# A change to a kernel

A Trainium2 kernel in Tile for eight cores. Each change is traced through the code before it is run; then its result is given, and at the end why.

## The inputs

From the reference program:

~~~python
kernel_name = 'mk_conv_preact_d1_conv_nchw64_01a86f'
~~~

The reference program's inputs, by name, type and shape, before any split over the cores:

~~~text
x: bfloat16 [2048, 64, 16, 16]
L0_conv_w_up: bfloat16 [64, 64, 4, 4]
L0_conv_b_up: bfloat16 [64]
L0_conv_w_left: bfloat16 [64, 64, 4, 4]
L0_conv_b_left: bfloat16 [64]
L0_conv_w_right: bfloat16 [64, 64, 4, 4]
L0_conv_b_right: bfloat16 [64]
~~~

## The kernel

This version passes the check below.

~~~python
import numpy as np
import concourse.bass as bass
from concourse import mybir
from concourse.libnrt import PhysicalAddress, logical_to_physical_core_id, get_dma_mask_from_physical
F32 = mybir.dt.float32
BF16 = mybir.dt.bfloat16
ACT = mybir.ActivationFunctionType
OP = mybir.AluOpType
ET = mybir.EngineType
N_ARMS = 128
ROUNDS = [2, 3, 3, 4, 5, 6, 6] + [8] * 14
OWN = 8
SMALL = 7
SLOTS = 4
STREAMS = 3
PF = 5
XBUFS = 7
WARM = {1: 3, 2: 8, 3: 5, 4: 5, 5: 5}
EARLY = (1, 2, 3, 4, 5)
ACT_STATS = 2
PER = sum(ROUNDS)
PER0 = sum(ROUNDS[:OWN])
assert 7 * PER + PER0 == 1024
TAPS = {
    "up": [(0, 0), (0, 1), (1, 1), (2, 1), (2, 2)],
    "left": [(1, 1), (2, 0), (2, 1), (2, 2), (3, 1)],
    "right": [(1, 1), (2, 1), (2, 2), (2, 3), (3, 3)],
}
CONVS = ["up", "left", "right"]
ORG = {"up": (0, 0), "left": (1, 0), "right": (1, 1)}
def out_mask():
    m = np.ones((16, 16), np.uint8)
    for i in range(9):
        m[i, 7 + i : 16] = 0
    for i in range(7):
        m[9 + i, 0 : i + 1] = 0
    m[0, 4:7] = 0
    m[1, 6:8] = 0
    for i, j in [(2, 8), (3, 9), (6, 12), (7, 13), (8, 14), (9, 14), (10, 14), (11, 15)]:
        m[i, j] = 0
    m[13:, 14:] = 0
    m[15, 13] = 0
    m[15, 7:9] = 0
    for i, j in [(13, 5), (14, 6), (8, 0), (9, 1), (7, 0), (3, 0)]:
        m[i, j] = 0
    m[0:3, 0:2] = 0
    m[0, 2] = 0
    return m
WRAPS = [
    (108, 120, [(13, -11, 2), (37, 37, 4)]),
    (139, 127, [(74, 74, 2)]),
    (23, 239, [(234, -198, 2), (20, 20, 4)]),
    (21, 249, [(247, -209, 2), (17, 17, 4)]),
    (82, 298, [(176, -256, 2)]),
    (73, 301, [(194, -262, 2)]),
]
def input_shard_spec():
    return {}
def view(ap, off, dims):
    return bass.AP(ap.tensor, ap.offset + off, [ap.ap[0], *dims])
class Arm:
    def __init__(self, arm):
        self.rank = arm.logical % 8
        base = arm.logical - self.rank
        phys = [logical_to_physical_core_id(base + q, arm.node_id_4) for q in range(8)]
        masks = [get_dma_mask_from_physical(phys[q], phys[0]) for q in range(8)]
        root = PhysicalAddress.from_phys(phys[0], node_id=arm.node_id_4)
        self.to_root = dict(pid=root.pnc, routing_id=root.rid, dma_engine_mask=masks[self.rank])
        self.incs = [bin(m).count("1") for m in masks]
def kernel(tc, ins, outs):
    nc = tc.nc
    x, out = ins["x"], outs[0]
    xv = x[:, :, :, :].rearrange("(j b) c h w -> (b c) j (h w)", b=2)
    ov = out[:, :, :, :].rearrange("(j b) c h w -> (b c) j (h w)", b=2)
    import ml_dtypes
    eye = nc.inline_tensor(np.eye(128, dtype=ml_dtypes.bfloat16), name="eye")
    mask = np.stack([out_mask()[ORG[n][0] :: 2, ORG[n][1] :: 2].flatten() for n in CONVS])
    mask = nc.inline_tensor(np.broadcast_to(mask[None], (128, 3, 64)).copy(), name="mask")
    R = len(ROUNDS)
    offs = [sum(ROUNDS[:k]) for k in range(R)]
    owns = [p if k < OWN else 0 for k, p in enumerate(ROUNDS)]
    def at(r, k, n=1):
        o = 7 * offs[k] + sum(owns[:k]) + (owns[k] + (r - 1) * ROUNDS[k] if r else 0)
        return slice(o, o + n * ROUNDS[k])
    with (
        tc.sbuf_pool(name="const", bufs=1) as cp,
        tc.sbuf_pool(name="xp", bufs=1) as xp,
        tc.sbuf_pool(name="recv", bufs=SLOTS) as rp,
        tc.sbuf_pool(name="small", bufs=4) as sp,
        tc.psum_pool(name="ps", bufs=2) as pp,
        tc.psum_pool(name="pst", bufs=1) as pt,
    ):
        scratch = rp.tile([128, 7 * 2048], BF16, name="recv")
        wsb = scratch[0:64, : 3 * 2048].rearrange("o (v f) -> o v f", v=3)
        bsb = cp.tile([128, 3, 2, 64], BF16, name="bsb")
        eyesb = cp.tile([128, 128], BF16, name="eyesb")
        msb = cp.tile([128, 3, 64], mybir.dt.uint8, name="msb")
        wl = cp.tile([128, 3, 5, 128], BF16, name="wl")
        ones = cp.tile([128, 512], BF16, name="ones")
        zeros = cp.tile([128, 512], BF16, name="zeros")
        warm = cp.tile([1, 1], F32, name="warm")
        eps = cp.tile([128, 1], F32, name="eps")
        ys = [cp.tile([128, 8, 18, 18], BF16, name=f"y{i}") for i in range(3)]
        xbuf = [xp.tile([128, 8, 256], BF16, name=f"xt{i}") for i in range(XBUFS)]
        xts = [cp.tile([128, P, 256], BF16, name=f"xs{k}") for k, P in enumerate(ROUNDS[:SMALL])]
        xts += [xbuf[i % XBUFS] for i in range(R - SMALL)]
        def load_w(eng, v):
            wd = ins["L0_conv_w_" + CONVS[v]][:, :, :, :].rearrange("o c h w -> o (c h w)")
            eng.dma_start(
                out=wsb[:, v].rearrange("o (b f) -> o b f", b=2),
                in_=bass.AP(wd.tensor, wd.offset, [wd.ap[0], [0, 2], wd.ap[1]]),
            )
        with tc.manual_schedule(engines={ET.SP}):
            for arm in tc.SwitchCoreId([ET.SP], n=N_ARMS):
                nc.sync.dma_start(out=xts[0][:], in_=xv[:, at(arm.logical % 8, 0)])
            nc.sync.dma_start(out=eyesb[:], in_=eye[:])
            load_w(nc.sync, 1)
            load_w(nc.sync, 0)
            for arm in tc.SwitchCoreId([ET.SP], n=N_ARMS):
                nc.sync.dma_start(out=xts[1][:], in_=xv[:, at(arm.logical % 8, 1)])
            load_w(nc.sync, 2)
            for arm in tc.SwitchCoreId([ET.SP], n=N_ARMS):
                r = arm.logical % 8
                for k in range(2, PF if r else OWN - 1):
                    nc.sync.dma_start(out=xts[k][:], in_=xv[:, at(r, k)])
        nc.gpsimd.dma_start(out=msb[:], in_=mask[:])
        nc.gpsimd.memset(bsb[:], 0.0)
        for v, n in enumerate(CONVS):
            bd = ins["L0_conv_b_" + n][:]
            nc.gpsimd.dma_start(out=bsb[0:1, v], in_=bass.AP(bd.tensor, bd.offset, [[0, 1], [0, 2], bd.ap[0]]))
        for y, j in [(ys[1], 0), (ys[2], 0), (ys[0], 2)]:
            nc.gpsimd.memset(view(y[:], j * 324, [[324, 8 - j], [17 * 18, 2], [1, 18]]), 0.0)
            nc.gpsimd.memset(view(y[:], j * 324, [[324, 8 - j], [18, 18], [17, 2]]), 0.0)
        def prepare():
            nc.vector.memset(zeros[:], 0.0)
            nc.vector.memset(ones[:], 1.0)
            nc.vector.memset(warm[:], 1.0)
            nc.vector.memset(eps[:], 1e-5)
            nc.scalar.activation(out=warm[:], in_=warm[:], func=ACT.Sqrt)
            nc.vector.memset(view(ys[0][:], 0, [[324, 2], [17 * 18, 2], [1, 18]]), 0.0)
            nc.vector.memset(wl[0:64, :, :, 64:128], 0.0)
            nc.vector.memset(view(ys[0][:], 0, [[324, 2], [18, 18], [17, 2]]), 0.0)
            nc.vector.memset(wl[64:128, :, :, 0:64], 0.0)
        def warmup(n):
            for _ in range(n):
                nc.tensor.matmul(heat[:], zeros[:, :128], zeros[:], start=True, stop=True)
        def weights(v):
            wps = pp.tile([128, 5, 64], BF16, name="wps", tag=f"cv{v}")
            for t, (a, b) in enumerate(TAPS[CONVS[v]]):
                src = view(wsb, v * 2048 + a * 4 + b, [[16, 128]])
                nc.tensor.transpose(wps[:, t], src, eyesb[0:64, 0:64])
            for p in (0, 64):
                half = (slice(p, p + 64), v, slice(None), slice(p, p + 64))
                if v < 2:
                    nc.scalar.copy(wl[half], wps[p : p + 64])
                else:
                    nc.vector.tensor_copy(wl[half], wps[p : p + 64])
        def stats(k):
            P, xt = ROUNDS[k], xts[k]
            if k == ACT_STATS:
                hs = sp.tile([128, 8, 2], F32, name="hs")
                junk = cp.tile([128, 256], BF16, name="junk")
                return hs, [
                    lambda j=j, i=i, func=func, scale=scale: nc.scalar.activation(
                        out=junk[:], in_=xt[:, j], func=func, scale=scale, accum_out=hs[:, j, i : i + 1]
                    )
                    for j in range(P)
                    for i, (func, scale) in enumerate([(ACT.Identity, 1 / 512), (ACT.Square, 512**-0.5)])
                ]
            st = sp.tile([128, 8, 2, 6], F32, name="st")
            return st, [lambda j=j: nc.vector.bn_stats(out=st[:, j, 0], in_=xt[:, j]) for j in range(P)]
        def moments(k, st):
            P = ROUNDS[k]
            mv = sp.tile([128, 8, 2], F32, name="mv")
            sd = sp.tile([128, 8], F32, name="sd")
            rstd = sp.tile([128, 8], F32, name="rstd")
            nmr = sp.tile([128, 8], F32, name="nmr")
            mean, var = mv[:, :P, 0], mv[:, :P, 1]
            sd, rstd, nmr = sd[:, :P], rstd[:, :P], nmr[:, :P]
            stt = nc.vector.scalar_tensor_tensor
            swap = [i ^ 1 for i in range(32)]
            if k == ACT_STATS:
                other = sp.tile([128, 8, 2], F32, name="other")
                before = [
                    lambda: nc.vector.stream_shuffle(out=other[:, :P], in_=st[:, :P], mask=swap),
                    lambda: nc.vector.tensor_tensor(out=mv[:, :P], in0=st[:, :P], in1=other[:, :P], op=OP.add),
                    lambda: stt(out=sd, in0=mean, scalar=-1.0, in1=mean, op0=OP.mult, op1=OP.mult),
                    lambda: nc.vector.tensor_tensor(out=sd, in0=var, in1=sd, op=OP.add),
                    lambda: nc.vector.tensor_scalar_max(out=var, in0=sd, scalar1=0.0),
                ]
            else:
                before = [
                    lambda: nc.vector.stream_shuffle(out=st[:, :P, 1], in_=st[:, :P, 0], mask=swap),
                    *(lambda j=j: nc.vector.bn_aggr(out=mv[:, j], in_=st[:, j]) for j in range(P)),
                ]
            sqrt = lambda: nc.scalar.activation(out=sd, in_=var, func=ACT.Sqrt, bias=eps[:])
            after = [
                lambda: nc.vector.reciprocal(rstd, sd),
                lambda: stt(out=nmr, in0=mean, scalar=-1.0, in1=rstd, op0=OP.mult, op1=OP.mult),
            ]
            return (rstd, nmr), before, sqrt, after
        def weave(one, two):
            for i in range(max(len(one), len(two))):
                for steps in (one, two):
                    if i < len(steps):
                        steps[i]()
        def normalize(k, rstd, nmr):
            P, xt, y = ROUNDS[k], xts[k], ys[k % 3]
            def one(j):
                y_j = y[:, j, 1:17, 1:17]
                x_j = xt[:, j].rearrange("p (h w) -> p h w", h=16)
                a, b = rstd[:, j : j + 1], nmr[:, j : j + 1]
                if k == 0:
                    nc.vector.tensor_scalar(out=y_j, in0=x_j, scalar1=a, scalar2=b, op0=OP.mult, op1=OP.add)
                else:
                    nc.scalar.activation(out=y_j, in_=x_j, func=ACT.Identity, bias=b, scale=a)
            return [lambda j=j: one(j) for j in range(P)]
        def wraps(k):
            P, y = ROUNDS[k], ys[k % 3]
            for i, (d, s, dims) in enumerate(WRAPS):
                copy = nc.vector.tensor_copy if k < 2 and i % 2 else nc.scalar.copy
                copy(
                    view(y[:], d, [[324, P], *([a, n] for a, _, n in dims)]),
                    view(y[:], s, [[324, P], *([b, n] for _, b, n in dims)]),
                )
        def convs(k):
            P, xt, y = ROUNDS[k], xts[k], ys[k % 3]
            pss = []
            for v, n in enumerate(CONVS):
                ps = pp.tile([128, 8, 8, 8], F32, name="cps", tag=f"cv{v}")
                pss.append(ps)
                r0, c0 = ORG[n]
                xo = view(xt[:], r0 * 16 + c0, [[256, P], [32, 8], [2, 8]])
                nc.tensor.matmul(ps[:, :P], eyesb[:], xo, start=True, stop=False)
                nc.tensor.matmul(
                    ps[:, :P], bsb[:, v].rearrange("a b o -> a (b o)"), ones[:, : P * 64], start=False, stop=False
                )
            for v, (n, ps) in enumerate(zip(CONVS, pss)):
                for t, (a, b) in enumerate(TAPS[n]):
                    rhs = view(y[:], a * 18 + b, [[324, P], [36, 8], [2, 8]])
                    nc.tensor.matmul(ps[:, :P], wl[:, v, t], rhs, start=False, stop=t == 4)
            return pss
        def adds(k, pss):
            P, xt = ROUNDS[k], xts[k]
            steps = []
            for v, n in enumerate(CONVS):
                r0, c0 = ORG[n]
                xo = view(xt[:], r0 * 16 + c0, [[256, P], [32, 8], [2, 8]])
                m = view(msb[:], v * 64, [[0, P], [8, 8], [1, 8]])
                steps.append(lambda xo=xo, m=m, ps=pss[v]: nc.vector.copy_predicated(xo, m, ps[:, :P]))
            return steps
        def exchange(k):
            P, xt, f = ROUNDS[k], xts[k], k + PF
            recv = rp.tile([128, 7 * 2048], BF16, name="recv")
            with tc.collective(
                replica_groups=[list(range(8))],
                shared_outs=[recv[:]],
                sems=2,
                alternate_barrier_sems=True,
                stream=f"s{k % STREAMS}",
            ) as cc:
                for arm in tc.SwitchCoreId([ET.Pool, ET.SP], n=N_ARMS):
                    me = Arm(arm)
                    r = me.rank
                    if r:
                        send = cc.remote_dma(
                            recv[:, (r - 1) * P * 256 : r * P * 256],
                            xt[:, :P].rearrange("p j f -> p (j f)"),
                            remote_sem=cc.sems[r // 4],
                            **me.to_root,
                        )
                        if f < R:
                            with tc.issue_after(send.ins):
                                nc.gpsimd.dma_start(out=xts[f][:, : ROUNDS[f]], in_=xv[:, at(r, f)])
                    else:
                        if OWN <= f < SMALL + XBUFS:
                            nc.gpsimd.memset(xts[f][:], 0.0)
                        cc.wait_entry_barrier(synchronizes=[recv[:]])
                        if k < OWN:
                            nc.sync.dma_start(out=ov[:, at(0, k)], in_=xt[:, :P])
                        if k == 0:
                            nc.sync.dma_start(out=xts[OWN - 1][:], in_=xv[:, at(0, OWN - 1)])
                        for sem, q, n in [(cc.sems[0], 1, 3), (cc.sems[1], 4, 4)]:
                            src = recv[:, (q - 1) * P * 256 : (q - 1 + n) * P * 256]
                            cc.wait_inc(sem, sum(me.incs[q : q + n]), acquire=[src])
                            nc.sync.dma_start(
                                out=ov[:, at(q, k, n)], in_=src.rearrange("p (j f) -> p j f", f=256)
                            )
        heat = pt.tile([128, 512], F32, name="heat")
        with tc.manual_schedule(engines={ET.PE, ET.DVE, ET.Activation}):
            prepare()
            warmup(8)
            st = {k: stats(k) for k in range(R)}
            mo = {}
            def bn(k):
                return st[k][1] if k < R else []
            def before(k):
                mo[k] = moments(k, st[k][0])
                return mo[k][1]
            weave(bn(0), [])
            weave(before(0), [])
            mo[0][2]()
            weights(1)
            weave(mo[0][3], [])
            warmup(1)
            weights(0)
            weave(normalize(0, *mo[0][0]), [])
            wraps(0)
            warmup(2)
            weights(2)
            warmup(2)
            weave(bn(1), [])
            add = adds(0, convs(0))
            weave(before(1), add)
            weave(bn(2)[:-1], [])
            mo[1][2]()
            weave(bn(2)[-1:], [])
            weave(mo[1][3], [])
            warmup(10)
            exchange(0)
            add = []
            for k in range(R):
                norm = normalize(k + 1, *mo[k + 1][0]) if k + 1 < R else []
                if k + 2 < R:
                    next_bn = bn(k + 3)
                    steps = before(k + 2)
                    _, _, sqrt, after = mo[k + 2]
                    if k == 0:
                        weave(steps, next_bn[:2])
                        weave(norm, [])
                        wraps(k + 1)
                        sqrt()
                        weave(next_bn[2:], [])
                        weave(after, [])
                    elif k in EARLY:
                        weave(steps, add)
                        weave(norm, [])
                        wraps(k + 1)
                        sqrt()
                        weave(next_bn[:1], [])
                        weave(after, next_bn[1:])
                    else:
                        n = len(next_bn) // 2
                        weave(steps, next_bn[:n])
                        weave(norm[:3], [])
                        sqrt()
                        weave(norm[3:], [])
                        wraps(k + 1)
                        weave(next_bn[n : n + 1], [])
                        weave(after, [])
                        weave(add, next_bn[n + 1 :])
                else:
                    weave(norm, [])
                    if norm:
                        wraps(k + 1)
                    weave(add, [])
                if k:
                    exchange(k)
                if k + 1 < R:
                    add = adds(k + 1, convs(k + 1))
                warmup(WARM.get(k + 1, 0))
~~~

## The check

Each version is built for the chip and then run in the instruction-level simulator with its race detector on. The run must end, and the outputs must be finite and agree with the reference within bounds. A version can fail by a data race, a semaphore race, a deadlock, NaN or inf, wrong values, a read of memory that it has not written, or a refusal by the build. The simulator fills memory that was never written with NaN and refuses most reads of bytes that still belong to an earlier tile. Tile gives a tile its slot at its first write; tiles of one tag take their slots in the order in which the code first writes them, while other ready work may be reordered; a deadlock over slots is found when the kernel is built.

## Change 1, to the kernel above

~~~diff
--- before.py
+++ after.py
@@ -17,7 +17,6 @@
 XBUFS = 7
 WARM = {1: 3, 2: 8, 3: 5, 4: 5, 5: 5}
 EARLY = (1, 2, 3, 4, 5)
-ACT_STATS = 2
 PER = sum(ROUNDS)
 PER0 = sum(ROUNDS[:OWN])
 assert 7 * PER + PER0 == 1024
@@ -27,6 +26,7 @@
     "right": [(1, 1), (2, 1), (2, 2), (2, 3), (3, 3)],
 }
 CONVS = ["up", "left", "right"]
+ORDER = (1, 0, 2)
 ORG = {"up": (0, 0), "left": (1, 0), "right": (1, 1)}
 def out_mask():
     m = np.ones((16, 16), np.uint8)
@@ -116,13 +116,10 @@
             nc.sync.dma_start(out=eyesb[:], in_=eye[:])
             load_w(nc.sync, 1)
             load_w(nc.sync, 0)
-            for arm in tc.SwitchCoreId([ET.SP], n=N_ARMS):
-                nc.sync.dma_start(out=xts[1][:], in_=xv[:, at(arm.logical % 8, 1)])
             load_w(nc.sync, 2)
             for arm in tc.SwitchCoreId([ET.SP], n=N_ARMS):
-                r = arm.logical % 8
-                for k in range(2, PF if r else OWN - 1):
-                    nc.sync.dma_start(out=xts[k][:], in_=xv[:, at(r, k)])
+                for k in range(1, PF):
+                    nc.sync.dma_start(out=xts[k][:], in_=xv[:, at(arm.logical % 8, k)])
         nc.gpsimd.dma_start(out=msb[:], in_=mask[:])
         nc.gpsimd.memset(bsb[:], 0.0)
         for v, n in enumerate(CONVS):
@@ -151,22 +148,12 @@
                 nc.tensor.transpose(wps[:, t], src, eyesb[0:64, 0:64])
             for p in (0, 64):
                 half = (slice(p, p + 64), v, slice(None), slice(p, p + 64))
-                if v < 2:
+                if v:
                     nc.scalar.copy(wl[half], wps[p : p + 64])
                 else:
                     nc.vector.tensor_copy(wl[half], wps[p : p + 64])
         def stats(k):
             P, xt = ROUNDS[k], xts[k]
-            if k == ACT_STATS:
-                hs = sp.tile([128, 8, 2], F32, name="hs")
-                junk = cp.tile([128, 256], BF16, name="junk")
-                return hs, [
-                    lambda j=j, i=i, func=func, scale=scale: nc.scalar.activation(
-                        out=junk[:], in_=xt[:, j], func=func, scale=scale, accum_out=hs[:, j, i : i + 1]
-                    )
-                    for j in range(P)
-                    for i, (func, scale) in enumerate([(ACT.Identity, 1 / 512), (ACT.Square, 512**-0.5)])
-                ]
             st = sp.tile([128, 8, 2, 6], F32, name="st")
             return st, [lambda j=j: nc.vector.bn_stats(out=st[:, j, 0], in_=xt[:, j]) for j in range(P)]
         def moments(k, st):
@@ -179,20 +166,10 @@
             sd, rstd, nmr = sd[:, :P], rstd[:, :P], nmr[:, :P]
             stt = nc.vector.scalar_tensor_tensor
             swap = [i ^ 1 for i in range(32)]
-            if k == ACT_STATS:
-                other = sp.tile([128, 8, 2], F32, name="other")
-                before = [
-                    lambda: nc.vector.stream_shuffle(out=other[:, :P], in_=st[:, :P], mask=swap),
-                    lambda: nc.vector.tensor_tensor(out=mv[:, :P], in0=st[:, :P], in1=other[:, :P], op=OP.add),
-                    lambda: stt(out=sd, in0=mean, scalar=-1.0, in1=mean, op0=OP.mult, op1=OP.mult),
-                    lambda: nc.vector.tensor_tensor(out=sd, in0=var, in1=sd, op=OP.add),
-                    lambda: nc.vector.tensor_scalar_max(out=var, in0=sd, scalar1=0.0),
-                ]
-            else:
-                before = [
-                    lambda: nc.vector.stream_shuffle(out=st[:, :P, 1], in_=st[:, :P, 0], mask=swap),
-                    *(lambda j=j: nc.vector.bn_aggr(out=mv[:, j], in_=st[:, j]) for j in range(P)),
-                ]
+            before = [
+                lambda: nc.vector.stream_shuffle(out=st[:, :P, 1], in_=st[:, :P, 0], mask=swap),
+                *(lambda j=j: nc.vector.bn_aggr(out=mv[:, j], in_=st[:, j]) for j in range(P)),
+            ]
             sqrt = lambda: nc.scalar.activation(out=sd, in_=var, func=ACT.Sqrt, bias=eps[:])
             after = [
                 lambda: nc.vector.reciprocal(rstd, sd),
@@ -210,7 +187,7 @@
                 y_j = y[:, j, 1:17, 1:17]
                 x_j = xt[:, j].rearrange("p (h w) -> p h w", h=16)
                 a, b = rstd[:, j : j + 1], nmr[:, j : j + 1]
-                if k == 0:
+                if k == 0 or (k, j) == (1, 0):
                     nc.vector.tensor_scalar(out=y_j, in0=x_j, scalar1=a, scalar2=b, op0=OP.mult, op1=OP.add)
                 else:
                     nc.scalar.activation(out=y_j, in_=x_j, func=ACT.Identity, bias=b, scale=a)
@@ -223,8 +200,8 @@
                     view(y[:], d, [[324, P], *([a, n] for a, _, n in dims)]),
                     view(y[:], s, [[324, P], *([b, n] for _, b, n in dims)]),
                 )
-        def convs(k):
-            P, xt, y = ROUNDS[k], xts[k], ys[k % 3]
+        def starts(k):
+            P, xt = ROUNDS[k], xts[k]
             pss = []
             for v, n in enumerate(CONVS):
                 ps = pp.tile([128, 8, 8, 8], F32, name="cps", tag=f"cv{v}")
@@ -235,16 +212,18 @@
                 nc.tensor.matmul(
                     ps[:, :P], bsb[:, v].rearrange("a b o -> a (b o)"), ones[:, : P * 64], start=False, stop=False
                 )
-            for v, (n, ps) in enumerate(zip(CONVS, pss)):
-                for t, (a, b) in enumerate(TAPS[n]):
+            return pss
+        def taps(k, pss):
+            P, y = ROUNDS[k], ys[k % 3]
+            for v in ORDER:
+                for t, (a, b) in enumerate(TAPS[CONVS[v]]):
                     rhs = view(y[:], a * 18 + b, [[324, P], [36, 8], [2, 8]])
-                    nc.tensor.matmul(ps[:, :P], wl[:, v, t], rhs, start=False, stop=t == 4)
-            return pss
+                    nc.tensor.matmul(pss[v][:, :P], wl[:, v, t], rhs, start=False, stop=t == 4)
         def adds(k, pss):
             P, xt = ROUNDS[k], xts[k]
             steps = []
-            for v, n in enumerate(CONVS):
-                r0, c0 = ORG[n]
+            for v in ORDER:
+                r0, c0 = ORG[CONVS[v]]
                 xo = view(xt[:], r0 * 16 + c0, [[256, P], [32, 8], [2, 8]])
                 m = view(msb[:], v * 64, [[0, P], [8, 8], [1, 8]])
                 steps.append(lambda xo=xo, m=m, ps=pss[v]: nc.vector.copy_predicated(xo, m, ps[:, :P]))
@@ -279,7 +258,8 @@
                         if k < OWN:
                             nc.sync.dma_start(out=ov[:, at(0, k)], in_=xt[:, :P])
                         if k == 0:
-                            nc.sync.dma_start(out=xts[OWN - 1][:], in_=xv[:, at(0, OWN - 1)])
+                            for f in range(PF, OWN):
+                                nc.sync.dma_start(out=xts[f][:], in_=xv[:, at(0, f)])
                         for sem, q, n in [(cc.sems[0], 1, 3), (cc.sems[1], 4, 4)]:
                             src = recv[:, (q - 1) * P * 256 : (q - 1 + n) * P * 256]
                             cc.wait_inc(sem, sum(me.incs[q : q + n]), acquire=[src])
@@ -306,16 +286,16 @@
             weights(0)
             weave(normalize(0, *mo[0][0]), [])
             wraps(0)
+            pss = starts(0)
             warmup(2)
             weights(2)
-            warmup(2)
+            taps(0, pss)
             weave(bn(1), [])
-            add = adds(0, convs(0))
-            weave(before(1), add)
-            weave(bn(2)[:-1], [])
+            weave(before(1), adds(0, pss))
             mo[1][2]()
-            weave(bn(2)[-1:], [])
+            weave(bn(2)[:1], [])
             weave(mo[1][3], [])
+            pss = starts(1)
             warmup(10)
             exchange(0)
             add = []
@@ -326,12 +306,13 @@
                     steps = before(k + 2)
                     _, _, sqrt, after = mo[k + 2]
                     if k == 0:
-                        weave(steps, next_bn[:2])
                         weave(norm, [])
+                        weave(bn(2)[1:], [])
+                        weave(steps, next_bn[:1])
                         wraps(k + 1)
                         sqrt()
-                        weave(next_bn[2:], [])
-                        weave(after, [])
+                        weave(next_bn[1:3], [])
+                        weave(after, next_bn[3:])
                     elif k in EARLY:
                         weave(steps, add)
                         weave(norm, [])
@@ -357,5 +338,8 @@
                 if k:
                     exchange(k)
                 if k + 1 < R:
-                    add = adds(k + 1, convs(k + 1))
+                    if k:
+                        pss = starts(k + 1)
+                    taps(k + 1, pss)
+                    add = adds(k + 1, pss)
                 warmup(WARM.get(k + 1, 0))
~~~

### Trace

1. The diff, hunk by hunk.
 - `ACT_STATS` goes; `ORDER = (1, 0, 2)` arrives.
 - SP loads: `xts[1]` moves behind `load_w(nc.sync, 2)`; every rank, 0 included, now loads rounds 1 to 4 (rank 0 loaded up to 6).
 - `weights`: the copy into `wl` runs on Activation for v = 1, 2 and on DVE for v = 0.
 - `stats` and `moments`: round 2 uses `bn_stats`/`bn_aggr`; `hs`, `junk`, `other` go.
 - `normalize`: item (1, 0) moves to DVE.
 - `convs` splits into `starts` (residual and bias matmuls, tags `cv0..cv2`) and `taps` in `ORDER`; `adds` follows `ORDER`.
 - `exchange`, rank 0, k = 0: one load of `xts[7]` becomes a loop `for f in range(PF, OWN)` over `xts[5..7]`.
 - Prologue and k = 0 loop body: new interleaving of `starts(0)`, `weights(2)`, `taps(0)`, `bn(2)`, `starts(1)`.
 - Loop end: `starts(k + 1)` only if k, then `taps`.

2. SP loads. At PF = 5, `range(1, PF)` gives 1, 2, 3, 4, written into the separate tiles `xs1..xs4` with P = 3, 3, 4, 5. `at(r, k)` gives `ROUNDS[k]` columns, so the shapes match. Rounds 5 and 6 on rank 0 now depend on the exchange hunk (step 7).

3. PSUM slots. Do the open groups of `starts(0)` starve `weights(2)`? First writes per tag: cv1 has wps(1), cps0, cps1; cv0 has wps(0), cps0, cps1; cv2 has cps0, wps(2), cps1. With `bufs=2`, wps(2) takes the second slot of cv2 while cps0 is open. cps1 on cv2 takes the slot of wps(2), which is free once the Activation copies into `wl` have read it; the last reader of cps0 is the `copy_predicated` of `adds(0, pss)`. Those need `taps(0, pss)`, which PE issues before `starts(1)`. Then cps2 takes the slot of cps0. No cycle.
 Does anything between the start and the taps clear the has_written bits of cps0? The transposes go to wps, and `warmup` to `heat`, both in other banks. The Trainium skill's PSUM page limits the clear to the bank of the output, so the accumulation survives.

4. Operands of `starts(0)`: `xts[0]` and `eyesb` come by SP DMA, `bsb` by Pool memset and DMA, `ones` by `prepare()`. All are written earlier in the code under those names. `starts(1)` reads `xts[1]` before `adds(1)` alters it, as the residual requires. In the loop, `starts` runs for k = 1 to 19, giving rounds 2 to 20; rounds 0 and 1 are done in the prologue. Each round gets starts once and taps once.

5. Engine order. Round 2 statistics: `bn(2)[:1]` in the prologue and `bn(2)[1:]` at k = 0 cover j = 0, 1, 2 before `weave(steps, next_bn[:1])` runs the shuffle. `bn(3)` has 4 steps, split as [:1], [1:3], [3:]: all covered before `before(3)` at k = 1. Rounds 2 and 3 share tag `st` with 4 slots; st0 to st3 fit, and st4 follows the last read of st0.
 DVE normalisation of (1, 0) writes `y[:, 0, 1:17, 1:17]` of `ys[1]` from SBUF with pointer scalars already made by `mo[1][3]`; the operation is the one used for k = 0.
 Activation order: wraps(0), the wps(2) copies, sqrt(1), the norm of round 1, its wraps, sqrt(2). DVE finishes the moments of round 2 before its share of wraps(1), so sqrt(2) is fed. No cycle closes here.

6. `ORDER` in `adds`: masks and `pss[v]` are indexed by v, and the lambda binds `xo`, `m` and `ps` as defaults. The three outputs are disjoint by `ORG`, so the order does not matter to the values.

7. `exchange`. The first line is `P, xt, f = ROUNDS[k], xts[k], k + PF`, outside the arm loop. Inside, the branch for ranks 1 to 7 uses `if f < R:` and `nc.gpsimd.dma_start(out=xts[f][:, : ROUNDS[f]], in_=xv[:, at(r, f)])`. The new loop in the rank 0 branch is `for f in range(PF, OWN):`. Does it bind the same name?
 It does: both are in the body of `exchange`, with no function or comprehension between them. A Python `for` rebinds the local and leaves its last value, 7.

8. The arms by hand for k = 0, f = 5 on entry, taking the 128 arms in ascending `logical`.
 - logical 0, r = 0: `OWN <= f` is 8 <= 5, false. The loop loads `xts[5]`, `xts[6]`, `xts[7]`; f ends at 7.
 - logical 1, r = 1: f is 7, so the Pool DMA is `xts[7][:, :8]` from `at(1, 7)`. The load of `xts[5]` is not emitted.
 - logical 2 to 7: the same.
 - logical 8, r = 0: the loop runs again; later arms also see 7.
 The iteration order of `SwitchCoreId` is not printed; in ascending order every arm with r > 0 is affected. In any order, an arm traced after the first root arm is affected.

9. Does another line fill `xts[5]` on ranks 1 to 7? The SP prologue stops at k = 4. `exchange(k)` for k = 1 starts afresh with f = 6, and for k = 2 with f = 7; their root arms do not enter `if k == 0`. So f = 5 occurs only at k = 0. `xts[5]` is its own tile `xs5` (5 < SMALL), with no memset. Nothing writes it on those ranks before `bn(5)` reads it.
 The extra early load of `xts[7]` is repeated by `exchange(2)` with the same bytes into a tile not in use earlier; it is harmless by itself.

10. The first reader. At k = 2, `next_bn = bn(5)`, six `bn_stats` steps with `in_=xt[:, j]`, `xt = xts[5]`. At k = 2 the EARLY branch runs `weave(next_bn[:1], [])`, so `bn_stats` reads `xts[5][:, 0]` on ranks 1 to 7. Those bytes were never written on those cores, and memory never written holds NaN. The build may not notice, since the root arm does write the tile and gives it a slot. If the run went further, NaN would pass through the statistics, the normalisation and `exchange(5)` to the root's output.

11. Root side for completeness: rank 0 loads rounds 5, 6, 7 on SP, in the code after the entry barrier of exchange 0, and its memset range starts at f = 8 (k = 3). Its own `xts[5]` is filled. The semaphore waits `cc.wait_inc(sem, ...)` are unchanged.

12. Weighing. The slot order, split accumulation groups and interleavings hold. The rebound `f` is a certain fault on any schedule, given ascending arms: seven cores omit round 5 and then read unwritten SBUF at `bn(5)`. The forecast is a failure on a read of memory never written, with NaN as the nearest alternative description.

Verdict before the run: it reads memory that it has not written, or goes out of bounds (chance of passing: 3 in 100).

### Result

The version read memory that it had not written, or went out of bounds.

~~~text
concourse.bass_interp.WorkerFailure: Worker process crashed during simulation: 2 (exit code 1), 3 (exit code 1)
Worker 2 raised RuntimeError: Attempt to read data for sbuf tensor xs5_136 (id: 30) accessed memory that's uninitialized
(The other workers' errors are in this exception's `raised`, and on stderr.)
~~~

## Trying a fix

Steps 7 to 9 found this fault: the message's `xs5_136` is `xts[5]`, which workers 2 and 3 never load because `for f in range(PF, OWN)` in the root arm leaves `f` at 7. The repair must keep `f` at `k + PF` for the other arms; a loop name of its own does that.

~~~diff
--- before.py
+++ after.py
@@ -259,6 +259,6 @@
                             nc.sync.dma_start(out=ov[:, at(0, k)], in_=xt[:, :P])
                         if k == 0:
-                            for f in range(PF, OWN):
-                                nc.sync.dma_start(out=xts[f][:], in_=xv[:, at(0, f)])
+                            for g in range(PF, OWN):
+                                nc.sync.dma_start(out=xts[g][:], in_=xv[:, at(0, g)])
                         for sem, q, n in [(cc.sems[0], 1, 3), (cc.sems[1], 4, 4)]:
                             src = recv[:, (q - 1) * P * 256 : (q - 1 + n) * P * 256]
~~~

With the loop on `g`, ranks 1 to 7 load `xts[5]` in `exchange(0)` before `bn(5)` reads it, and the root still loads rounds 5 to 7. The name `g` is free in `exchange`, so nothing else is rebound. The remaining risk is a second fault behind the first, in the split accumulation groups or the slot order of `cv2`; the trace found both sound, and the root's loads precede their first readers. Chance of passing: 90 in 100.

The patched version passed the check.

The run confirms that the new loop name removes the uninitialised read and that no second fault shows in the simulator; the patched version was not run on a chip. The patch cures the fault: ranks 1 to 7 load round 5 again. It adds no wait and gives up no part of the change. Saving `k + PF` under another name for the other arms would also do. No hunk was tested alone.

## Why change 1 failed

The rule that decides is Python's scoping: a `for` target is a local of the enclosing function, and the body of `exchange` emits every arm in turn. Before the change the root arm loaded `xts[OWN - 1]` in a single statement that bound no name.

A chip would be harmed (not run): the ranks above 0 whose arms are traced after the first root arm would normalise and convolve leftover SBUF bytes and send the result to the root as round 5.

The trace in hindsight. The forecast before the first run was right. Steps 7 to 10 decided it, and they hold for the arms traced after the first root arm. Step 8 rested on ascending arm order, which is not printed; the message names only workers 2 and 3, which does not settle it.

The pass of the patched version supports steps 3 to 5 on the PSUM slots, the accumulation groups and the interleavings, in the simulator.

To carry over. When a change adds a Python loop or an assignment inside a function that emits code for several arms, check whether it rebinds a name that later arms or later lines still read with its old value.
